# A change to a kernel

A Trainium2 kernel in Tile. Each change is traced through the code before it is run; then its result is given, and at the end why.

## The inputs

From the reference program:

~~~python
kernel_name = 'mk_prb_d2_jaxref_r8_9703f1'
~~~

The reference program's inputs, by name, type and shape:

~~~text
L0_attn_x: float32 [4, 256, 512]
L0_attn_Wq_d: float32 [512, 12]
L0_attn_bq_d: float32 [12]
L0_attn_W_qk: float32 [12, 128]
L0_attn_b_qk: float32 [128]
L0_attn_Wkv_d: float32 [512, 4]
L0_attn_bkv_d: float32 [4]
L0_attn_Wv_u: float32 [4, 512]
L0_attn_bv_u: float32 [512]
L0_attn_Wo: float32 [512, 512]
L0_attn_bo: float32 [512]
L0_ffn_W_gate: float16 [1792, 512]
L0_ffn_W_up: float16 [1792, 512]
L0_ffn_W_down: float16 [512, 1792]
L1_attn_in_proj_w: float32 [512, 2048]
L1_attn_conv_w: float32 [1024, 4]
L1_attn_conv_b: float32 [1024]
L1_attn_x_proj_w: float32 [64, 1024]
L1_attn_dt_proj_w: float32 [1024, 32]
L1_attn_dt_bias: float32 [1024]
L1_attn_A_log: float32 [1024, 16]
L1_attn_D_param: float32 [1024]
L1_attn_out_proj_w: float32 [512, 1024]
L1_attn_dt_ln_w: float32 [32]
L1_attn_B_ln_w: float32 [16]
L1_attn_C_ln_w: float32 [16]
L1_ffn_base_W: float32 [512, 512]
L1_ffn_router_W: float32 [8, 512]
L1_ffn_lora_A: float32 [8, 512, 16]
L1_ffn_lora_B: float32 [8, 16, 512]
~~~

## The kernel

This version passes the check below. Parts that the changes do not touch are left out, as marked.

~~~python
from contextlib import ExitStack
import concourse.bass as bass
import concourse.tile as tile
from concourse import mybir
from concourse._compat import with_exitstack
F16 = mybir.dt.float16
F32 = mybir.dt.float32
F32R = mybir.dt.float32r
AF = mybir.ActivationFunctionType
ALU = mybir.AluOpType
AX = mybir.AxisListType
PSUM = bass.MemoryType.PSUM
DRAM = bass.MemoryType.DRAM
P = 128
B, S, D = 4, 256, 512
T = B * S
NTB = T // P
HC = D // P
NH, KVL, QL = 32, 4, 12
M = 1792
MC = M // P
DIN, NST, KC, RK = 1024, 16, 4, 32
DC = DIN // P
NE, LR = 8, 16
NG = 4
NB = P // NG
LN_EPS = 1e-5
RMS_EPS = 1e-6
C_ID, C_REP, C_MK, C_MQ, C_REV, C_BLK, C_END = 0, 128, 256, 260, 264, 280, 344
V_CW, V_CB, V_DB, V_AL, V_D, V_END = 0, 4, 5, 6, 22, 23
# ... lines 31 to 55 left out
):
    nc = tc.nc
    mm = nc.tensor.matmul
    ctx.enter_context(tc.manual_schedule())
    keep = ctx.enter_context(tc.tile_pool(name="keep", bufs=1))
    x = keep.tile([P, NTB, D], F32, name="x")
    cst = keep.tile([P, C_END], F32, name="cst")
    def load_block(tb, eng):
        eng.dma_start(x[:, tb, :], x_d[tb * P : (tb + 1) * P, :])
    load_block(0, nc.scalar)
# ... lines 66 to 71 left out
    eps = keep.tile([P, 3], F32, name="eps")
# ... lines 73 to 76 left out
    psmm = ctx.enter_context(tc.tile_pool(name="psmm", bufs=3, space=PSUM))
    ps0 = ExitStack()
    pssc = ps0.enter_context(tc.tile_pool(name="pssc", bufs=2, space=PSUM))
    psav = ps0.enter_context(tc.tile_pool(name="psav", bufs=1, space=PSUM))
    pre = ctx.enter_context(tc.tile_pool(name="pre", bufs=1, side="right"))
    att = ExitStack()
    ap1 = att.enter_context(tc.tile_pool(name="att", bufs=1, side="right"))
    wlat = ap1.tile([P, HC, 40], F32, name="wlat")
    nc.sync.dma_start(wlat[:, :, 0:32], wlat_d[:, :, 0:32])
    nc.sync.dma_start(wlat[:, :, 32:40], wlat_d[:, :, QL : QL + 8])
    wqk = ap1.tile([QL, 1 + 2 * P], F32, name="wqk")
    nc.sync.dma_start(wqk, wqk_d)
    blat = ap1.tile([P, 3], F32, name="blat")
    nc.sync.dma_start(blat, blat_d)
    mat = l0.enter_context(tc.tile_pool(name="mat", bufs=1))
    m_att = mat.tile([P, 2, D], F32, name="m_att")
    live = {}
    fold = ExitStack()
    make = fold.enter_context(tc.tile_pool(name="fold", bufs=1))
    bo = mat.tile([1, D + P], F32, name="bo")
    idh = ident.rearrange("p (g h r) -> p g h r", g=4, h=4)
    zq = make.tile([P, 4, 4 + P], F32, name="zq")
    nc.gpsimd.memset(zq, 0.0)
    zs = make.tile([40, 4, P], F32, name="zs")
    nc.gpsimd.memset(zs, 0.0)
    zz = make.tile([40, S], F32, name="zz")
    nc.gpsimd.memset(zz, 0.0)
    selq = ap1.tile([P, 4, 4 + P], F32R, name="selq")
    selk = ap1.tile([40, 4, P], F32R, name="selk")
    ks = ap1.tile([40, S], F32R, name="ks")
    mask = ap1.tile([P, 8], F32, name="mask")
    zk = ap1.tile([P, NTB, 56], F32, name="zk")
    nc.gpsimd.memset(zk, 0.0)
    mpl2 = []
    for i in range(2):
        t = ap1.tile([P, 2, 4, 32], F32, name=f"mpl{i}")
# ... lines 113 to 133 left out
    def masks():
        nc.vector.tensor_reduce(
            mask, ident.rearrange("p (h r) -> p r h", h=4)[:, 16:24, :], AX.X, ALU.add
        )
        nc.vector.tensor_scalar_mul(mask, mask, -1.0)
    def fold_load():
        live["wvt"] = ffn.tile([P, 4, P], F32, tag="g", name="wvt", bufs=2)
        nc.sync.dma_start(live["wvt"], wvt_d)
        live["wo"] = ap1.tile([P, 4, D], F32, tag="pe", name="wo", bufs=2)
        nc.sync.dma_start(live["wo"], wo_d)
        nc.sync.dma_start(bo, bo_d)
    def fold_att(hf):
        wvt, wo = live["wvt"], live["wo"]
        pm = psmm.tile([P, D], F32, tag="mm", name="pm")
        for c in range(2):
            mm(pm, lhsT=wvt[:, 2 * hf + c, :], rhs=wo[:, 2 * hf + c, :],
               start=(c == 0), stop=(c == 1 and hf == 1))
        if hf == 0:
            mm(pm, lhsT=bo[:, D : D + P], rhs=bo[:, 0:D], start=False, stop=True)
        nc.scalar.copy(m_att[:, hf, :], pm)
    tok = {}
    def ln_begin(th):
        tok[th] = (
            ap1.tile([P, HC, 512], F32, tag="pe", name="xnT", bufs=2),
            tuple(ffn.tile([P, HC, 512], F32R, tag=f"x{n}", name=f"x{n}") for n in ("hi", "lo")),
            ap1.tile([P, 4, 2], F32, tag="ln_mv", name="mv"),
            ap1.tile([P, 4], F32, tag="ln_rs", name="rs"),
        )
    def ln_stats(th, i):
        mv = tok[th][2]
        st = ap1.tile([P, 6], F32, tag="ln_st", name="st", bufs=2)
        nc.vector.bn_stats(st, x[:, 4 * th + i, :])
        nc.vector.bn_aggr(mv[:, i, :], st)
    def ln_root(th, i, n):
        mv, rs = tok[th][2:]
        nc.scalar.activation(rs[:, i : i + n], mv[:, i : i + n, 1], AF.Sqrt, bias=eps[:, 0:1])
    def ln_scale(th, i, n):
        mv, rs = tok[th][2:]
        nc.vector.reciprocal(rs[:, i : i + n], rs[:, i : i + n])
        for k in range(i, i + n):
            xn = ap1.tile([P, D], F32, tag="ln_xn", name="xn", bufs=2)
            nc.vector.tensor_scalar(
                xn, x[:, 4 * th + k, :], mv[:, k, 0:1], rs[:, k : k + 1], ALU.subtract, ALU.mult
            )
            tok[th, k] = xn
    def ln_turn(th, i):
        xnT, (hi, lo) = tok[th][:2]
        pt = psmm.tile([P, HC, P], F32, tag="mm", name="pt")
        for hc in range(HC):
            nc.tensor.transpose(pt[:, hc, :], tok[th, i][:, hc * P : (hc + 1) * P], ident)
        w = slice(i * P, (i + 1) * P)
        nc.scalar.copy(hi[:, :, w], pt)
        nc.scalar.copy(xnT[:, :, w], pt)
        tok[th, i] = pt
    def ln_rest(th, i):
        hi, lo = tok[th][1]
        w = slice(i * P, (i + 1) * P)
        nc.vector.tensor_tensor(lo[:, :, w], tok[th, i], hi[:, :, w].bitcast(F32), ALU.subtract)
    xns, first_ln = {}, {}
    def pre_stats(i):
        if i == 0:
            first_ln["mv"] = ap1.tile([P, 4, 2], F32, tag="ln_mv", name="mv")
            first_ln["rs"] = ap1.tile([P, 4], F32, tag="ln_rs", name="rs")
        st = ap1.tile([P, 6], F32, tag="ln_st", name="st", bufs=2)
        nc.vector.bn_stats(st, x[:, i, :])
        nc.vector.bn_aggr(first_ln["mv"][:, i, :], st)
    def pre_scale():
        mv, rs = first_ln["mv"], first_ln["rs"]
        nc.scalar.activation(rs[:, 0:2], mv[:, 0:2, 1], AF.Sqrt, bias=eps[:, 0:1])
        nc.scalar.preload_act_table_set("exp_and_others")
        nc.vector.reciprocal(rs[:, 0:2], rs[:, 0:2])
        for i in range(2):
            first_ln[i] = ap1.tile([P, D], F32, tag="ln_xn", name="xn", bufs=2)
            nc.vector.tensor_scalar(
                first_ln[i], x[:, i, :], mv[:, i, 0:1], rs[:, i : i + 1], ALU.subtract, ALU.mult
            )
    def pre_turn(i):
        if i == 0:
            xns[0] = pre.tile([P, HC, S], F32, tag="xn1T", name="xn1T")
        pt = psmm.tile([P, HC, P], F32, tag="mm", name="pt")
        for hc in range(HC):
            nc.tensor.transpose(pt[:, hc, :], first_ln[i][:, hc * P : (hc + 1) * P], ident)
        nc.vector.tensor_copy(xns[0][:, :, i * P : (i + 1) * P], pt)
    qs, kms = {}, {}
    def latents(b):
        xnT = tok[b // 2][0][:, :, b % 2 * S : (b % 2 + 1) * S]
        pl = psmm.tile([P, 2, S], F32, tag="mm", name="pl")
        for hc in range(HC):
            mm(pl[:40, 0, :], lhsT=wlat[:, hc, :], rhs=xnT[:, hc, :],
               start=(hc == 0), stop=(hc == HC - 1))
        kT = ap1.tile([8, S], F32, tag="kT", name="kT")
# ... lines 225 to 227 left out
        cq = ap1.tile([P, 512], F32, tag="rd", name="cq")[:QL, 0:S]
# ... lines 229 to 231 left out
        km = ap1.tile([P, 4, S], F32R, tag="km", name="km", bufs=2)
        for h in range(2):
            p = psmm.tile([P, 2, S], F32, tag="mm", name="pkm")
# ... lines 235 to 239 left out
        pq = psmm.tile([P, 2, S], F32, tag="mm", name="pq")
        q8 = ap1.tile([P, 2, S], F32, tag="q8", name="q8")
# ... lines 242 to 249 left out
        part = [ap1.tile([P, 2, S], F32R, tag=f"q{n}", name=f"q{n}") for n in ("hi", "lo")]
        nc.scalar.copy(part[0], q8)
        nc.vector.tensor_tensor(part[1], q8, part[0].bitcast(F32), ALU.subtract)
        yield
        pz = psmm.tile([P, 2, 8], F32, tag="mm", name="pz")
# ... lines 255 to 258 left out
        qg = ap1.tile([P, 4, 2, S], F32R, tag="qg", name="qg", bufs=2)
        qs[b] = qg
        for gq in range(4):
            p = psmm.tile([P, 2, S], F32, tag="mm", name="pqg")
            for hf in range(2):
                for k in range(2):
                    mm(p[:, hf, :], lhsT=selq[:, gq, 4 - 4 * k : 4 - 4 * k + P],
                       rhs=part[k][:, hf, :], start=(k == 0), stop=(k == 1))
            (nc.scalar.copy if gq % 2 else nc.vector.tensor_copy)(qg[:, gq], p)
            yield
    def scores_max(b, j):
        gq, hf, qb = j // 4, j // 2 % 2, j % 2
        sc = pssc.tile([P, 2, 512], F32, tag="sc", name="sc")
        for hp in range(2):
            mm(sc[:, hp, :], lhsT=qs[b][:, gq, hf, qb * P : (qb + 1) * P],
               rhs=kms[b][:, 2 * hp : 2 * hp + 2, :], start=True, stop=True)
        nc.vector.tensor_reduce(
            mpl2[b % 2][:, qb, :, 16 + 2 * gq + hf].rearrange("p (a i) -> p a i", a=2),
            sc.rearrange("p a (i k) -> p a i k", i=2), AX.X, ALU.max,
        )
    def put_max(b):
        pm = psmm.tile([P, S], F32, tag="mm", name="pmT")
# ... lines 281 to 285 left out
        for gq in range(4):
            for hf in range(2):
                g = 2 * gq + hf
                q = qs[b][:, gq, hf, :]
                nc.vector.scalar_tensor_tensor(
                    q, pm, mask[:, g : g + 1], q.bitcast(F32), ALU.mult, ALU.add
                )
    avs, pes = {}, {}
    def attend(b, k, t):
        c, h4 = k // 4, k % 4
        if t == 0:
            pes[b, k] = ap1.tile([P, 4, 512], F32, tag="pe", name="pe", bufs=2)
        sc = pssc.tile([P, 2, 512], F32, tag="sc", name="scT")
        for j in range(2):
            mm(sc[:, j, :], lhsT=kms[b][:, h4, c * P : (c + 1) * P], rhs=qs[b][:, 2 * t + j],
               start=True, stop=True)
        nc.scalar.activation(pes[b, k][:, 2 * t : 2 * t + 2, :], sc, AF.Exp)
    def weigh(b, k):
        c, h4 = k // 4, k % 4
        if k == 0:
            avs[b] = psav.tile([P, 2, S], F32, tag="av", name="av")
        for gq in range(4):
            mm(avs[b][32 * gq : 32 * gq + 32].rearrange("p a b -> p (a b)"),
               lhsT=zk[:, 2 * b + c, 24 - 8 * h4 : 56 - 8 * h4], rhs=pes[b, k][:, gq, :],
               start=(c == 0 and h4 == 0), stop=(c == 1 and h4 == 3))
    def normalize(b, ff):
        o8 = ap1.tile([P, 2, S], F32, tag="q8", name="o8")
        nc.scalar.copy(o8, avs[b])
        go(ff, 3)
        pd = psmm.tile([P, 2, S], F32, tag="mm", name="pden")
        mm(pd.rearrange("p a b -> p (a b)"), lhsT=rep, rhs=o8.rearrange("p a b -> p (a b)"),
           start=True, stop=True)
        rd = ap1.tile([P, 2, S], F32, tag="rd", name="rd")
        for i in range(2):
            w = slice(i * P, (i + 1) * P)
            nc.vector.reciprocal(rd[:, :, w], pd[:, :, w])
            nc.vector.tensor_tensor(
                o8ns[b // 2][:, :, b % 2 * S + i * P : b % 2 * S + (i + 1) * P],
# ... lines 324 to 328 left out
    NW = 2 * MC
    def load_w(i):
        if i < 2 * NW:
            t = ffn.tile([P, HC, P], F32R, tag="wgu", name="wgu", bufs=4)
            nc.gpsimd.dma_start(t, wgu_d[i % NW // 2, :, i % 2])
            wgus[i] = t
    def gate_up(th):
        hi, lo = hids[th]
        xs = tok[th][1]
        for m in range(MC):
            for k in range(2):
                i = th * NW + 2 * m + k
                load_w(i + 3)
                if th == 0 and k == 0 and m % 2 == 1:
                    nc.gpsimd.dma_start(wd[:, m - 1 : m + 1, :], wd_d[:, m - 1 : m + 1, :])
                ps = psmm.tile([P, 512], F32, tag="mm", name="pg" if k == 0 else "pu")
                for hc in range(HC):
# ... lines 346 to 350 left out
                if k == 0:
                    g = ffn.tile([P, 512], F32, tag="g", name="g", bufs=2)
                    nc.scalar.activation(g, ps, AF.Tanh, scale=0.5)
                    nc.vector.scalar_tensor_tensor(g, g, 1.0, ps, ALU.add, ALU.mult)
                else:
                    nc.vector.scalar_tensor_tensor(g, g, 0.5, ps, ALU.mult, ALU.mult)
                    nc.scalar.copy(hi[:, m, :], g)
                    nc.gpsimd.tensor_tensor(lo[:, m, :], g, hi[:, m, :].bitcast(F32), ALU.subtract)
                yield
    def down(th, i):
        tb = 4 * th + i
        po = psmm.tile([P, D], F32, tag="mm", name="po")
        for hf in range(2):
            mm(po, lhsT=o8ns[th][:, hf, i * P : (i + 1) * P], rhs=m_att[:, hf, :],
               start=(hf == 0), stop=False)
        yield
        for m in range(MC):
            for j in range(2):
                mm(po, lhsT=hids[th][j][:, m, i * P : (i + 1) * P], rhs=wd[:, m, :],
                   start=False, stop=(m == MC - 1 and j == 1))
            if m < MC - 1 or th:
                yield
        if tb < 6:
            nc.vector.tensor_tensor(x[:, tb, :], x[:, tb, :], po, ALU.add)
        else:
            live["last", tb] = po
        yield
    def add_last(tb):
        nc.vector.tensor_tensor(x[:, tb, :], x[:, tb, :], live.pop(("last", tb)), ALU.add)
    def go(gen, n=1000):
        for _ in range(n):
            if next(gen, 1) == 1:
                break
    def hidden(th):
        o8ns[th] = hid.tile([P, 2, 512], F32, tag="o8n", name="o8n")
        hids[th] = tuple(
            hid.tile([P, MC, 512], F32R, tag=f"h{n}", name=f"h{n}") for n in ("hi", "lo")
        )
    def attention(b, ff, after, first, step, side=()):
# ... lines 390 to 411 left out
    ffn = att.enter_context(tc.tile_pool(name="ffn", bufs=1, side="right"))
# ... lines 413 to 431 left out
    fold_load()
    for tb in range(4, NTB):
        load_block(tb, nc.sync)
    hid = l0.enter_context(tc.tile_pool(name="hid", bufs=1))
    wd = hid.tile([P, MC, D], F32R, name="wd")
    hidden(0)
    ff = gate_up(0)
# ... lines 439 to 443 left out
    for j in range(16):
        scores_max(0, j)
        if j in (4, 8):
            fold_att(j // 8)
            go(ff, 1)
        else:
            go(ff, 2 if j % 3 else 1)
        if j % 2 == 1:
            go(second, 1)
    go(second)
    attention(0, ff, True, 8, 4)
    attention(1, ff, False, 8, 2, [(ln_begin, 1)] + [(ln_stats, 1, i) for i in range(4)]
              + [(ln_root, 1, 0, 4), (ln_scale, 1, 0, 2)])
    go(ff)
    ff = (0 for i in range(4) for _ in down(0, i))
# ... lines 459 to 478 left out
    ff = gate_up(1)
    attention(2, ff, True, 10, 4)
    attention(3, ff, False, 10, 4, [(pre_stats, 0), (pre_stats, 1), (pre_scale,), (pre_turn, 0),
                                    (pre_turn, 1)])
# ... lines 483 to 485 left out
    w1 = ctx.enter_context(tc.tile_pool(name="w1", bufs=1, side="right"))
    psx = ctx.enter_context(tc.tile_pool(name="psx", bufs=1, space=PSUM))
    psy = ctx.enter_context(tc.tile_pool(name="psy", bufs=1, space=PSUM))
    psb = ctx.enter_context(tc.tile_pool(name="psb", bufs=1, space=PSUM))
    scr = ctx.enter_context(tc.tile_pool(name="scr", bufs=4, space=DRAM))
    HALF = DC // 2
    NP = DC // 2
    NU = NST // NG
    PER = DC * NU
    xcs, nrms, dts, szs, crows = {}, {}, {}, {}, {}
    def weights(d, c0):
        t = w1.tile([P, 2, HC, P], F32, tag="w_in", name="w_in", bufs=3)
        nc.sync.dma_start(t, d[:, c0 : c0 + 2])
        return t
    w_of = {}
    t = w_of["x", 0, 0] = w1.tile([P, 2, HC, P], F32, tag="w_in", name="w_in", bufs=3)
    for i in range(2):
        nc.sync.dma_start(t[:, i], inx_d[:, i])
    vec = w1.tile([P, DC, V_END], F32, name="vec")
# ... lines 505 to 507 left out
    al = w1.tile([P, NG, DC, NST], F32, tag="u", name="al")
    xpw = w1.tile([P, DC, 64], F32, name="xpw")
    lnw = w1.tile([64, 1], F32, name="lnw")
    dtw = w1.tile([RK, DIN], F32, name="dtw")
    def load_rest():
        for n in range(NG):
            for k in range(NG):
                nc.sync.dma_start(
                    al[n * NB : (n + 1) * NB, k],
                    vec_d[k * NB : (k + 1) * NB, :, V_AL : V_AL + NST],
                )
        nc.sync.dma_start(xpw, xp_d)
        nc.sync.dma_start(lnw, lnw_d)
        nc.sync.dma_start(dtw, dtw_d)
    aneg = w1.tile([P, DC, NG, NU], F32, name="aneg")
    stack = w1.tile([P, NB], F32, name="stack")
    bcsel = w1.tile([64, 2, NU, P], F32, name="bcsel")
# ... lines 525 to 529 left out
    dgs = w1.tile([P, DC, P], F32, name="dgs")
    pads = []
    for i in range(2):
        t = w1.tile([P, 2, KC - 1 + S], F32, name=f"pad{i}")
# ... lines 534 to 536 left out
    def decay_tile(pool):
        t = pool.tile([P, NG, S], F32, name=f"decay{len(decay)}")
        nc.gpsimd.memset(t[:, :, 0:1], 0.0)
        decay.append(t)
    decay_tile(w1)
    ysum = psy.tile([P, S], F32, name="ysum")
    brow = [psb.tile([P, 2, S], F32, name=f"brow{i}") for i in range(2)]
    def odd(b):
        return act if b % 2 else w1
    def exp_set():
        nc.scalar.preload_act_table_set("natural_log_exp_and_others")
    def inv_root(out, v, e):
        nc.scalar.activation(out, v, AF.Ln, bias=e)
        nc.scalar.activation(out, out, AF.Exp, scale=-0.5)
    def norm_stats(b):
        mv = w1.tile([P, 2, 2], F32, tag="mv1", name="mv1", bufs=2)
        for i in range(2):
            st = w1.tile([P, 6], F32, tag="st1", name="st1", bufs=2)
            nc.vector.bn_stats(st, x[:, 2 * b + i, :])
            nc.vector.bn_aggr(mv[:, i, :], st)
        rs = w1.tile([P, 2], F32, tag="rsn", name="rsn", bufs=2)
        inv_root(rs, mv[:, :, 1], eps[:, 0:1])
        live["ln", b] = mv, rs
    def norm_scale(b):
        mv, rs = live["ln", b]
        sh = w1.tile([P, 2], F32, tag="sh1", name="sh1", bufs=2)
        nc.vector.scalar_tensor_tensor(sh, mv[:, :, 0], -1.0, rs, ALU.mult, ALU.mult)
        out = []
        for i in range(2):
            t = w1.tile([P, D], F32, tag="xnt", name="xnt", bufs=2)
            nc.scalar.activation(t, x[:, 2 * b + i, :], AF.Identity, bias=sh[:, i : i + 1],
                                 scale=rs[:, i : i + 1])
            out.append(t)
        live["xnt", b] = out
    def norm_turn(b, i):
        pt = psmm.tile([P, HC, P], F32, tag="mm", name="pt")
        for hc in range(HC):
            nc.tensor.transpose(pt[:, hc, :], live["xnt", b][i][:, hc * P : (hc + 1) * P], ident)
        live["pt", b, i] = pt
    act, late_w = None, {}
    def norm_copy(b, i):
        if i == 0:
            xns[b] = (act if b % 2 else pre).tile([P, HC, S], F32, tag="xn1T", name="xn1T")
        nc.scalar.copy(xns[b][:, :, i * P : (i + 1) * P], live["pt", b, i])
    def px_mm(b, p, i):
        if i == 0:
            live["px", b, p] = psmm.tile([P, 2, S], F32, tag="mm", name="px")
        w, px = w_of["x", b, p], live["px", b, p]
        for hc in range(HC):
            mm(px[:, i, :], lhsT=w[:, i, hc, :], rhs=xns[b][:, hc, :],
               start=(hc == 0), stop=(hc == HC - 1))
    def conv_in(b, p):
        px = live["px", b, p]
        if p == 0:
            xcs[b] = (act if b % 3 else w1).tile([P, DC, S], F32, tag=f"xc{b % 3}", name="xc")
        nc.scalar.copy(pads[p % 2][:, :, KC - 1 :], px)
        for i in range(2):
            v = vec[:, 2 * p + i, :]
            nc.scalar.activation(xcs[b][:, 2 * p + 1, :] if i else px[:, 0, :], px[:, i, :],
                                 AF.Identity, bias=v[:, V_CB : V_CB + 1],
                                 scale=v[:, V_CW + KC - 1 : V_CW + KC])
        tp = w1.tile([P, KC - 1, S], F32, tag="tap", name="tap")
        for k in range(KC - 1):
            nc.scalar.activation(tp[:, k, :], pads[p % 2][:, 1, k : k + S], AF.Identity,
                                 scale=vec[:, 2 * p + 1, V_CW + k : V_CW + k + 1])
        live["tap"] = tp
    def conv_taps(b, p):
        px, c = live["px", b, p], 2 * p
        for k in range(KC - 1):
            nc.vector.scalar_tensor_tensor(
                px[:, 0, :] if k < KC - 2 else xcs[b][:, c, :], pads[p % 2][:, 0, k : k + S],
                vec[:, c, V_CW + k : V_CW + k + 1], px[:, 0, :], ALU.mult, ALU.add,
            )
        xc = xcs[b][:, c + 1, :]
        for k in range(KC - 1):
            nc.gpsimd.tensor_tensor(xc, xc, live["tap"][:, k, :], ALU.add)
    def conv_silu(b, z=None):
        nc.scalar.activation(xcs[b], xcs[b], AF.Silu)
        if z is not None:
            gate_silu(*z)
        else:
            exp_set()
    def pp_mm(b, h):
        if h == 0:
            live["pp"] = psmm.tile([P, 2, S], F32, tag="mm", name="pp")
        for c in range(h * HALF, (h + 1) * HALF):
            mm(live["pp"][:64, 0, :], lhsT=xpw[:, c, :], rhs=xcs[b][:, c, :],
               start=(c == 0), stop=(c == DC - 1))
    def pp_square(b):
        pp = live["pp"]
        sq = w1.tile([64, S], F32, tag="sq", name="sq")
        nc.scalar.activation(sq, pp[:64, 0, :], AF.Square)
        mm(pp[:64, 1, :], lhsT=cst[:64, C_BLK : C_BLK + 64], rhs=sq, start=True, stop=True)
        live["rs"] = w1.tile([64, S], F32, tag="sq", name="rs1")
        inv_root(live["rs"], pp[:64, 1, :], eps[:64, 1:2])
    def pp_norm(b):
        rs = live["rs"]
        nrms[b] = w1.tile([64, S], F32, tag="nrm", name="nrm")
        nc.vector.scalar_tensor_tensor(
            nrms[b], live["pp"][:64, 0, :], lnw[:, 0:1], rs, ALU.mult, ALU.mult
        )
    def b_rows(b, i):
        for g in (2 * i, 2 * i + 1):
            mm(brow[i][:, g % 2, :], lhsT=bcsel[:, 0, g, :], rhs=nrms[b], start=True, stop=True)
    def c_rows(b, i):
        pc = psmm.tile([P, 2, S], F32, tag="mm", name="pcr")
        for j in range(2):
            mm(pc[:, j, :], lhsT=bcsel[:, 1, 2 * i + j, :], rhs=nrms[b], start=True, stop=True)
        if i == 0:
            crows[b] = odd(b).tile([P, NU, S], F32, tag="cr", name="cr")
        nc.scalar.copy(crows[b][:, 2 * i : 2 * i + 2, :], pc)
    def step_in(b, h, q, part=(0, 1)):
        if q == 0 and part[0] == 0:
            dts[b, h] = odd(h).tile([P, HALF, S], F32, tag="dt", name="dt")
            live["u"] = w1.tile([P, HALF, S], F32, tag="u", name="u")
        pd = psmm.tile([P, 2, S], F32, tag="mm", name="pdt")
        for i in part:
            c = h * HALF + 2 * q + i
            mm(pd[:, i, :], lhsT=dtw[:, c * P : (c + 1) * P], rhs=nrms[b][0:RK, :],
               start=True, stop=True)
        for i in part:
            j = 2 * q + i
            db = vec[:, h * HALF + j, V_DB : V_DB + 1]
            nc.scalar.activation(live["u"][:, j, :], pd[:, i, :], AF.Abs, bias=db)
            nc.scalar.activation(dts[b, h][:, j, :], pd[:, i, :], AF.Relu, bias=db)
    def step_exp(b, h, q=slice(0, 4)):
        if q.start == 0:
            live["lw"] = w1.tile([P, HALF, S], F32, tag="lw", name="lw")
            live["e"] = w1.tile([P, HALF, S], F32, tag="e", name="e")
        u, w, e = (live[n][:, q, :] for n in ("u", "lw", "e"))
        nc.scalar.activation(u, u, AF.Exp, scale=-1.0)
        nc.scalar.activation(w, u, AF.Identity, bias=1.0)
        nc.scalar.activation(e, w, AF.Identity, bias=eps[:, 2:3])
        nc.scalar.activation(w, w, AF.Ln)
    def step_out(b, h, q, k):
        s = slice(2 * q, 2 * q + 2)
        e, dt = live["e"][:, s, :], dts[b, h][:, s, :]
        if k == 0:
            nc.gpsimd.tensor_tensor(e, live["u"][:, s, :], e, ALU.subtract)
        elif k == 1:
            nc.gpsimd.tensor_tensor(e, e, live["lw"][:, s, :], ALU.add)
        else:
            nc.gpsimd.tensor_tensor(dt, dt, e, ALU.add)
            send("dt", b, 2 * h + q, dt)
    def step_x(b, p):
        du = w1.tile([P, 2, S], F32, tag="xnt", name="du", bufs=2)
        q = 2 * (p % (NP // 2))
        nc.gpsimd.tensor_tensor(
            du, dts[b, p // (NP // 2)][:, q : q + 2, :], xcs[b][:, 2 * p : 2 * p + 2, :], ALU.mult
        )
        send("du", b, p, du)
    def send(n, b, p, t):
        live[n, b, p] = scr.tile([2, P, S], F32, tag=n, name=f"{n}d")
        nc.sync.dma_start(live[n, b, p].rearrange("c p t -> p c t"), t)
    def spread(n, b, c):
        t = w1.tile([P, NG, S], F32, tag=f"{n}s", name=f"{n}s", bufs=2)
        src = live[n, b, c // 2][c % 2].rearrange("(k j) t -> j k t", k=NG)
        for i in range(NG):
            nc.sync.dma_start(t[i * NB : (i + 1) * NB], src)
        live[n + "s", b, c] = t
    def pz_mm(b, p, i):
        if i == 0:
            live["pz", b, p] = psmm.tile([P, 2, S], F32, tag="mm", name="pz1")
        w, pz = w_of["z", b, p], live["pz", b, p]
        for hc in range(HC):
            mm(pz[:, i, :], lhsT=w[:, i, hc, :], rhs=xns[b][:, hc, :],
               start=(hc == 0), stop=(hc == HC - 1))
    def gate_silu(b, *ps):
        for p in ps:
            szs[b, p] = act.tile([P, 2, S], F32, tag="sz", name="sz", bufs=3)
            nc.scalar.activation(szs[b, p], live["pz", b, p], AF.Silu)
        exp_set()
    lent = {
        "d": ("d", "w_in", "d", "w_in"), "h": ("w_in", "u", "w_in", "u"),
        "hc": ("w_in", "lw", "e", "lw"),
    }
    def lend(n, u):
        tag = lent[n][u]
        return w1.tile([P, NG, S], F32, tag=tag, name=n, bufs=3 if tag == "w_in" else 1)
    def decays(u):
        b, c, g = u // PER, u % PER // NU, u % NU
        if u >= len(lent["d"]):
            da = decay[u % len(decay)]
        elif lent["d"][u] == "d":
            da = decay[0]
        else:
            da = lend("d", u)
            nc.gpsimd.memset(da[:, :, 0:1], 0.0)
        live["da", u] = da
        for k in range(NG):
            nc.scalar.activation(da[:, k, 1:], live["dts", b, c][:, k, 1:], AF.Exp,
                                 scale=aneg[:, c, k, g : g + 1])
    def scan_in(u):
        b, c, g = u // PER, u % PER // NU, u % NU
        bx = psx.tile([P, NG, S], F32, tag="bx", name="bx")
        nc.vector.tensor_tensor(
            bx, brow[g // 2][:, g % 2, :].unsqueeze(1).to_broadcast([P, NG, S]), live["dus", b, c], ALU.mult
        )
        live["bx"] = bx
    def scan(u, parts=1):
        b, c, g = u // PER, u % PER // NU, u % NU
        da, bx = live.pop(("da", u)), live["bx"]
        if u < len(lent["h"]):
            h, hc = lend("h", u), lend("hc", u)
        else:
            h = act.tile([P, NG, S], F32, tag="h", name="h", bufs=2)
            hc = act.tile([P, NG, S], F32, tag="hc", name="hc", bufs=3)
        for k in range(parts):
            n = slice(k * NG // parts, (k + 1) * NG // parts)
            nc.vector.tensor_tensor_scan(
                h[:, n].rearrange("p n t -> p (n t)"), da[:, n].rearrange("p n t -> p (n t)"),
                bx[:, n].rearrange("p n t -> p (n t)"), 0.0, ALU.mult, ALU.add,
            )
            nc.gpsimd.tensor_tensor(
                hc[:, n], h[:, n],
                crows[b][:, g, :].unsqueeze(1).to_broadcast([P, NG // parts, S]), ALU.mult,
            )
        live["hc", u] = hc
    def states_sum(u):
        b, c, g = u // PER, u % PER // NU, u % NU
        hc = live.pop(("hc", u))
        if g == 0:
            mm(ysum, lhsT=dgs[:, c, :], rhs=xcs[b][:, c, :], start=True, stop=False)
        for k in range(NG):
            mm(ysum[k * NB : (k + 1) * NB, :], lhsT=stack, rhs=hc[:, k, :],
               start=False, stop=(g == NU - 1))
    def close_chunk(b, c):
        nc.vector.tensor_tensor(
            xcs[b][:, c, :], ysum, szs[b, c // 2][:, c % 2, :], ALU.mult
        )
    def router(b, i):
        if i == 0:
            live["ml"] = act.tile([P, NR, NE + P], F32, tag="ml", name="ml")
        pr = psmm.tile([P, NE + P], F32, tag="mm", name="pr")
        for hc in range(HC):
            mm(pr, lhsT=xns[b + i // 2][:, hc, i % 2 * P : (i % 2 + 1) * P], rhs=late_w["rl"][:, hc, :],
               start=(hc == 0), stop=(hc == HC - 1))
        nc.scalar.copy(live["ml"][:, i, :], pr)
    NR = 4
    m1 = w1.tile([P, NR], F32, name="m1")
    b2 = w1.tile([P, NR], F32, name="b2")
    ex = w1.tile([P, NR, NE], F32, name="ex")
    sel2 = w1.tile([P, NR, NE], F32, name="sel2")
    rev = cst[:, C_REV : C_REV + NE].unsqueeze(1).to_broadcast([P, NR, NE])
    def over(v):
        return v.unsqueeze(2).to_broadcast([P, NR, NE])
    def first_of(out, tmp, val, top):
        nc.vector.tensor_reduce(top, val, AX.X, ALU.max)
        nc.vector.tensor_tensor(tmp, val, over(top), ALU.is_equal)
        nc.vector.tensor_tensor(tmp, tmp, rev, ALU.mult)
        nc.vector.tensor_reduce(m1, tmp, AX.X, ALU.max)
        nc.vector.tensor_tensor(out, tmp, over(m1), ALU.is_equal)
    def route_exp(b):
        lg = live["ml"][:, :, 0:NE]
        nc.vector.tensor_reduce(m1, lg, AX.X, ALU.max)
        nc.vector.tensor_tensor(ex, lg, over(m1), ALU.subtract)
        nc.scalar.activation(ex, ex, AF.Exp)
    def route(b):
        w = psx.tile([P, NG, S], F32, tag="bx", name="w")
# ... lines 796 to 799 left out
        first_of(sel, sel, ex, m2)
        nc.vector.scalar_tensor_tensor(best, sel, -4.0, ex, ALU.mult, ALU.add)
        first_of(sel2, tmp, best, b2)
        nc.vector.tensor_tensor(sel, sel, sel2, ALU.add)
        nc.vector.tensor_tensor(sel, sel, ex, ALU.mult)
        nc.vector.tensor_tensor(m2, m2, b2, ALU.add)
        nc.vector.reciprocal(b2, m2)
        nc.vector.scalar_tensor_tensor(sel, sel, 2.0, over(b2), ALU.mult, ALU.mult)
        for n in range(2):
            mid = act.tile([P, 2, NE, LR], F32, tag="mid", name="mid", bufs=2)
# ... lines 810 to 815 left out
    def expert_turn(b):
        pt = psmm.tile([P, S], F32, tag="mm", name="pt1")
        for i in range(2):
            nc.tensor.transpose(
                pt[:, i * P : (i + 1) * P], live["mid", b][:, i].rearrange("p e r -> p (e r)"), ident
            )
        live["mt"] = act.tile([P, S], F32, tag="mt", name="mt")
        nc.scalar.copy(live["mt"], pt)
    def dense(b, i, k):
        if k == 0:
            live["po", b, i] = psmm.tile([P, D], F32, tag="mm", name="po1")
        for hc in (2 * k, 2 * k + 1):
            mm(live["po", b, i], lhsT=xns[b][:, hc, i * P : (i + 1) * P], rhs=late_w["bw"][:, hc, :],
               start=(hc == 0), stop=False)
    def expert_out(b, i):
        mm(live["po", b, i], lhsT=ident, rhs=x[:, 2 * b + i, :], start=False, stop=False)
        mm(live["po", b, i], lhsT=live["mt"][:, i * P : (i + 1) * P], rhs=late_w["lb"],
           start=False, stop=False)
    def out_mm(b, i, c):
        mm(live["po", b, i], lhsT=xcs[b][:, c, i * P : (i + 1) * P], rhs=late_w["ow"][:, c, :],
           start=False, stop=(c == DC - 1))
    def out_x(b, i):
        tb = 2 * b + i
        nc.scalar.copy(x[:, tb, :], live.pop(("po", b, i)))
        nc.sync.dma_start(out_d[tb * P : (tb + 1) * P, :], x[:, tb, :])
    def load_x(b, p):
        w_of["x", b, p] = weights(inx_d, 2 * p)
    def load_z(b, p):
        w_of["z", b, p] = weights(inz_d, 2 * p)
    exp_set()
    ff = (0 for i in range(4) for _ in down(1, i))
    go(ff, 9)
    for c in range(DC):
        nc.gpsimd.tensor_scalar(
            dgs[:, c, :], ident, vec[:, c, V_D : V_D + 1], 1.0, ALU.mult, ALU.mult
        )
    for p in range(NP):
# ... lines 853 to 861 left out
    px = live["px", 0, 3]
    nc.scalar.copy(pads[1][:, :, KC - 1 :], px)
    for i in range(2):
        v = vec[:, 6 + i, :]
        nc.scalar.activation(px[:, i, :], px[:, i, :], AF.Identity, bias=v[:, V_CB : V_CB + 1],
                             scale=v[:, V_CW + KC - 1 : V_CW + KC])
    for i in range(2):
        for k in range(KC - 1):
            nc.vector.scalar_tensor_tensor(
                px[:, i, :] if k < KC - 2 else xcs[0][:, 6 + i, :], pads[1][:, i, k : k + S],
                vec[:, 6 + i, V_CW + k : V_CW + k + 1], px[:, i, :], ALU.mult, ALU.add,
            )
    nc.scalar.activation(xcs[0][:, 0:6, :], xcs[0][:, 0:6, :], AF.Silu)
    nc.scalar.activation(xcs[0][:, 6:8, :], xcs[0][:, 6:8, :], AF.Silu)
    exp_set()
    sel = w1.tile([P, KC - 1, S], F32, tag="tap", name="sel").rearrange("p k t -> p (k t)")
# ... lines 878 to 881 left out
    for n in range(NG):
        w = slice(n * NB, (n + 1) * NB)
        nc.scalar.activation(
            aneg[w], al[w].rearrange("p k c (g n) -> p c k g n", n=NG)[:, :, :, :, n], AF.Exp
        )
    nc.gpsimd.tensor_scalar(aneg, aneg, -1.0, 1.0, ALU.mult, ALU.mult)
    go(ff, 8)
    pp_mm(0, 0)
# ... lines 890 to 893 left out
    for j in range(2):
        step_in(0, 0, 0, (j,))
        step_exp(0, 0, slice(j, j + 1))
    b_rows(0, 0)
    c_rows(0, 0)
    u, e, lw = live["u"], live["e"], live["lw"]
    dt = dts[0, 0]
    du = w1.tile([P, 2, S], F32, tag="xnt", name="du", bufs=2)
    for j, eng in ((0, nc.vector), (1, nc.gpsimd)):
        eng.tensor_tensor(e[:, j, :], u[:, j, :], e[:, j, :], ALU.subtract)
        eng.tensor_tensor(e[:, j, :], e[:, j, :], lw[:, j, :], ALU.add)
        eng.tensor_tensor(dt[:, j, :], dt[:, j, :], e[:, j, :], ALU.add)
        eng.tensor_tensor(du[:, j, :], dt[:, j, :], xcs[0][:, j, :], ALU.mult)
    go(ff, 9)
    pdts = psx.tile([P, NG, S], F32, tag="bx", name="pdts")
    for k in range(NG):
        mm(pdts[:, k, :], lhsT=sel[:, k * P : (k + 1) * P], rhs=dt[:, 0, :], start=True, stop=True)
    live["dts", 0, 0] = w1.tile([P, NG, S], F32, tag="dts", name="dts", bufs=2)
    live["dus", 0, 0] = w1.tile([P, NG, S], F32, tag="dus", name="dus", bufs=2)
    nc.vector.tensor_copy(live["dts", 0, 0], pdts)
    for i in range(2):
        pdu = psmm.tile([P, 2, S], F32, tag="mm", name="pdus")
        for k in range(2):
            mm(pdu[:, k, :], lhsT=sel[:, (2 * i + k) * P : (2 * i + k + 1) * P], rhs=du[:, 0, :],
               start=True, stop=True)
        nc.vector.tensor_copy(live["dus", 0, 0][:, 2 * i : 2 * i + 2, :], pdu)
    for n, t in (("dt", dt[:, 1, :]), ("du", du[:, 1, :])):
        live[n, 0, 0] = scr.tile([2, P, S], F32, tag=n, name=f"{n}d")
        nc.sync.dma_start(live[n, 0, 0][1], t)
    decays(0)
    scan_in(0)
    spread("dt", 0, 1)
    spread("du", 0, 1)
    b_rows(0, 1)
    c_rows(0, 1)
    decays(1)
    step_in(0, 0, 1)
    step_exp(0, 0, slice(2, 4))
    def open_act():
        nonlocal act
        l0.close()
        act = ctx.enter_context(tc.tile_pool(name="act", bufs=1))
        decay_tile(act)
        decay_tile(act)
        for n, shape, d in (("rl", [P, HC, NE + P], rl_d), ("bw", [P, HC, D], base_d),
                            ("lb", [P, D], lb_d), ("ow", [P, DC, D], ow_d)):
            late_w[n] = act.tile(shape, F32, name=n)
            nc.sync.dma_start(late_w[n], d)
    at, late_at = {}, {}
    def put(b, s, f, *a):
        at.setdefault(b * PER + s, []).append((f, a))
    def put_late(b, s, f, *a):
        late_at.setdefault(b * PER + s, []).append((f, a))
    for b in range(B):
        nxt = b + 1
        if b:
            put(b, 0, b_rows, b, 1)
            put(b, 0, spread, "du", b, 1)
            for c in range(DC):
                put(b, c // 2, out_mm, b - 1, 1, c)
            put(b, 3, out_x, b - 1, 1)
            put(b, 4, dense, b - 1, 0, 0)
            put(b, 5, dense, b - 1, 0, 1)
            put(b, 5, expert_out, b - 1, 0)
            for c in range(DC):
                put(b, 6 + c, out_mm, b - 1, 0, c)
            put(b, 15, out_x, b - 1, 0)
        else:
            for k in range(3):
                put(b, k, step_out, b, 0, 1, k)
            put(b, 2, step_x, b, 1)
            put(b, 1, load_z, b, 0)
            put(b, 4, load_z, b, 1)
            for p, u in ((0, 2), (1, 6)):
                for i in range(2):
                    put(b, u, pz_mm, b, p, i)
            put(b, 2, go, ff)
            put(b, 4, gate_silu, b, 0)
            put(b, 8, gate_silu, b, 1)
            put_late(b, 2, add_last, 6)
            put_late(b, 3, add_last, 7)
        if b:
            put(b, 0, gate_silu, b, 0, 1)
        o = 0 if b else 3
        put(b, 1 if b else 5, step_in, b, 1, 0)
        put(b, 2 if b else 6, step_in, b, 1, 1)
        put(b, 3 if b else 7, step_exp, b, 1)
        for q in range(2):
            for k in range(3):
                put(b, 5 + o + 3 * q + k, step_out, b, 1, q, k)
        for p in (2, 3):
            put(b, 3 * p + 2 + o, step_x, b, p)
        for c in range(2, DC):
            o = 0 if b or c < 4 else 1
            put(b, 4 * c - 6 + o, spread, "dt", b, c)
            put(b, 4 * c - 4 + o, spread, "du", b, c)
        put(b, 10, load_z, b, 2)
        put(b, 12, load_z, b, 3)
        for p, at_i, at_g in ((2, (14, 15), 16), (3, (19, 21), 23)):
            for i in range(2):
                put(b, at_i[i], pz_mm, b, p, i)
            if p == 3 or nxt == B:
                put(b, at_g, gate_silu, b, p)
        if nxt < B:
            o = 0 if b else 1
            put(b, 0 if b else 2, norm_stats, nxt)
            put(b, 2 + o, norm_scale, nxt)
            put(b, 3 + o, norm_turn, nxt, 0)
            put(b, 4 + o, norm_copy, nxt, 0)
            put(b, 4 + o, norm_turn, nxt, 1)
            put(b, 5 + o, norm_copy, nxt, 1)
            for p in range(NP):
                put(b, 2 * p if b else (5, 6, 7, 8)[p], load_x, nxt, p)
                for i in range(2):
                    put(b, 6 + o + 2 * p + i, px_mm, nxt, p, i)
                put(b, 8 + o + 2 * p, conv_in, nxt, p)
                put(b, 9 + o + 2 * p, conv_taps, nxt, p)
            put(b, 16 + o, conv_silu, nxt, (b, 2))
            put(b, 17 + o, pp_mm, nxt, 0)
            put(b, 18, pp_mm, nxt, 1)
            put(b, 19, pp_square, nxt)
            put_late(b, 20, pp_norm, nxt)
            put(b, 21, step_in, nxt, 0, 0)
            put(b, 22, step_in, nxt, 0, 1)
            put(b, 22, c_rows, nxt, 0)
            put(b, 23, step_exp, nxt, 0)
            put(b, 23, c_rows, nxt, 1)
            for q in range(2):
                for k in range(3):
                    put(b, 24 + 3 * q + k, step_out, nxt, 0, q, k)
            put(b, 27, step_x, nxt, 0)
            put(b, 27, spread, "dt", nxt, 0)
            put(b, 29, spread, "du", nxt, 0)
            put(b, 30, step_x, nxt, 1)
            put(b, 30, b_rows, nxt, 0)
            put(b, 31, spread, "dt", nxt, 1)
            put(b, 23, load_z, nxt, 0)
            put(b, 25, load_z, nxt, 1)
            for k, u in enumerate((27, 28, 29, 31)):
                put(b, u, pz_mm, nxt, k // 2, k % 2)
            if b % 2 == 0:
                for i, u in enumerate((16, 17, 18, 20)):
                    put(b, u, router, b, i)
                put(b, 22, route_exp, b)
# ... lines 1038 to 1041 left out
            put(b, 27, expert_out, b, 1)
        else:
            put(b, 12, expert_turn, b)
            put(b, 17, dense, b, 0, 0)
            put(b, 18, dense, b, 0, 1)
            put(b, 18, expert_out, b, 0)
            put(b, 20, dense, b, 1, 0)
            put(b, 21, dense, b, 1, 1)
            put(b, 21, expert_out, b, 1)
    total = B * PER
    late = []
    for u in range(total + 2):
        if u < 2:
            go(ff, 12)
        if 3 <= u < total - 2:
            decays(u + 2)
        for f, a in at.get(u, ()):
            f(*a)
        if u < total:
            if u:
                scan_in(u)
        last = u - 2
        if last >= 0 and last % NU == NU - 1:
            c = last % PER // NU
            close_chunk(last // PER, c)
            if last // PER == B - 1:
                late.append(c)
        if u < total:
            scan(u, 1 if u < total - 1 else 4)
            if u == 2:
                open_act()
            if u < 3:
                decays(u + 2)
        for f, a in late_at.get(u, ()):
            f(*a)
        if late and u >= total - PER + 22:
            c = late.pop(0)
            for i in range(2):
                out_mm(B - 1, i, c)
        if 1 <= u <= total:
            states_sum(u - 1)
    for i in range(2):
        for c in late:
            out_mm(B - 1, i, c)
        out_x(B - 1, i)
def _layout(i):
    import numpy as np
    def f32(shape):
        return np.zeros(shape, np.float32)
    def chunked(w, n=P):
        return w.reshape(-1, n, w.shape[1]).transpose(1, 0, 2)
    row = np.arange(P)
    hh, r, h4 = row // 8, row % 8, (row // 8) % 4
# ... lines 1095 to 1100 left out
    cst[:, C_REV : C_REV + 2 * NE] = np.tile(np.arange(NE, 0, -1), 2)[None, :]
    for a, z in ((0, RK), (RK, RK + NST), (RK + NST, RK + 2 * NST)):
        cst[a:z, C_BLK + a : C_BLK + z] = 1.0 / (z - a)
    wlat = f32((D, QL + P))
# ... lines 1105 to 1126 left out
    wgu = wgu.reshape(2, MC, P, HC, P).transpose(1, 4, 0, 3, 2)
    w_in = i["L1_attn_in_proj_w"].reshape(HC, P, 2, DC, P).transpose(2, 1, 3, 0, 4)
    vec = np.concatenate(
        [i["L1_attn_conv_w"], i["L1_attn_conv_b"][:, None], i["L1_attn_dt_bias"][:, None],
         i["L1_attn_A_log"], i["L1_attn_D_param"][:, None]], axis=1,
    )
    lora_a = i["L1_ffn_lora_A"].transpose(1, 0, 2).reshape(D, NE * LR)
    return {
# ... lines 1135 to 1143 left out
        "wd": chunked(i["L0_ffn_W_down"].T),
        "inx": w_in[0],
        "inz": w_in[1],
        "vec": chunked(vec),
        "xp": chunked(i["L1_attn_x_proj_w"].T),
        "dtw": i["L1_attn_dt_proj_w"].T,
        "lnw": np.concatenate(
            [i["L1_attn_dt_ln_w"], i["L1_attn_B_ln_w"], i["L1_attn_C_ln_w"]]
        )[:, None],
        "ow": chunked(i["L1_attn_out_proj_w"].T),
        "base": chunked(i["L1_ffn_base_W"].T),
        "rl": chunked(np.concatenate([i["L1_ffn_router_W"].T, lora_a], axis=1)),
        "lb": i["L1_ffn_lora_B"].reshape(NE * LR, D),
    }
def kernel(**inputs):
# ... lines 1159 to 1164 left out
    for name, a in laid.items():
        a = np.ascontiguousarray(a)
        arrays[f"in_{name}"] = a
        args.append(
            nc.dram_tensor(f"in_{name}", a.shape, mybir.dt.from_np(a.dtype), kind="ExternalInput").ap()
        )
    args.append(nc.dram_tensor("out_0", (T, D), F32, kind="ExternalOutput").ap())
# ... lines 1172 to 1176 left out
~~~

## The check

Each version is built for the chip and then run in the instruction-level simulator with its race detector on. The run must end, and the outputs must be finite and agree with the reference within bounds. A version can fail by a data race, a semaphore race, a deadlock, NaN or inf, wrong values, a read of memory that it has not written, or a refusal by the build. The simulator fills memory that was never written with NaN and refuses most reads of bytes that still belong to an earlier tile. Tile gives a tile its slot at its first write; tiles of one tag take their slots in the order in which the code first writes them, while other ready work may be reordered; a deadlock over slots is found when the kernel is built.

## Change 1, to the kernel above

~~~diff
--- before.py
+++ after.py
@@ -370,7 +370,7 @@
                    start=False, stop=(m == MC - 1 and j == 1))
             if m < MC - 1 or th:
                 yield
-        if tb < 6:
+        if tb < 5:
             nc.vector.tensor_tensor(x[:, tb, :], x[:, tb, :], po, ALU.add)
         else:
             live["last", tb] = po
@@ -668,6 +668,24 @@
         nc.scalar.activation(w, u, AF.Identity, bias=1.0)
         nc.scalar.activation(e, w, AF.Identity, bias=eps[:, 2:3])
         nc.scalar.activation(w, w, AF.Ln)
+    def one_step(c):
+        pd = psmm.tile([P, 2, S], F32, tag="mm", name="pdt")[:, 0, :]
+        mm(pd, lhsT=dtw[:, c * P : (c + 1) * P], rhs=nrms[0][0:RK, :], start=True, stop=True)
+        t = live["one"] = w1.tile([P, KC - 1, S], F32, tag="tap", name="one")
+        u, w, e = (t[:, k, :] for k in range(3))
+        db = vec[:, c, V_DB : V_DB + 1]
+        nc.scalar.activation(u, pd, AF.Abs, bias=db)
+        nc.scalar.activation(dts[0, 0][:, c, :], pd, AF.Relu, bias=db)
+        nc.scalar.activation(u, u, AF.Exp, scale=-1.0)
+        nc.scalar.activation(w, u, AF.Identity, bias=1.0)
+        nc.scalar.activation(e, w, AF.Identity, bias=eps[:, 2:3])
+        nc.scalar.activation(w, w, AF.Ln)
+    def one_out(c):
+        u, w, e = (live["one"][:, k, :] for k in range(3))
+        dt = dts[0, 0][:, c, :]
+        nc.gpsimd.tensor_tensor(e, u, e, ALU.subtract)
+        nc.gpsimd.tensor_tensor(e, e, w, ALU.add)
+        nc.gpsimd.tensor_tensor(dt, dt, e, ALU.add)
     def step_out(b, h, q, k):
         s = slice(2 * q, 2 * q + 2)
         e, dt = live["e"][:, s, :], dts[b, h][:, s, :]
@@ -707,8 +725,8 @@
             nc.scalar.activation(szs[b, p], live["pz", b, p], AF.Silu)
         exp_set()
     lent = {
-        "d": ("d", "w_in", "d", "w_in"), "h": ("w_in", "u", "w_in", "u"),
-        "hc": ("w_in", "lw", "e", "lw"),
+        "d": ("d", "w_in", "d", "w_in"), "h": ("w_in", "u", "e", "u"),
+        "hc": ("w_in", "lw", "w_in", "lw"),
     }
     def lend(n, u):
         tag = lent[n][u]
@@ -904,7 +922,7 @@
         eng.tensor_tensor(e[:, j, :], e[:, j, :], lw[:, j, :], ALU.add)
         eng.tensor_tensor(dt[:, j, :], dt[:, j, :], e[:, j, :], ALU.add)
         eng.tensor_tensor(du[:, j, :], dt[:, j, :], xcs[0][:, j, :], ALU.mult)
-    go(ff, 9)
+    go(ff, 5)
     pdts = psx.tile([P, NG, S], F32, tag="bx", name="pdts")
     for k in range(NG):
         mm(pdts[:, k, :], lhsT=sel[:, k * P : (k + 1) * P], rhs=dt[:, 0, :], start=True, stop=True)
@@ -927,8 +945,7 @@
     b_rows(0, 1)
     c_rows(0, 1)
     decays(1)
-    step_in(0, 0, 1)
-    step_exp(0, 0, slice(2, 4))
+    one_step(2)
     def open_act():
         nonlocal act
         l0.close()
@@ -937,8 +954,11 @@
         decay_tile(act)
         for n, shape, d in (("rl", [P, HC, NE + P], rl_d), ("bw", [P, HC, D], base_d),
                             ("lb", [P, D], lb_d), ("ow", [P, DC, D], ow_d)):
-            late_w[n] = act.tile(shape, F32, name=n)
-            nc.sync.dma_start(late_w[n], d)
+            late_w[n] = act.tile(shape, F32, name=n), d
+    def load_late(n):
+        t, d = late_w[n]
+        nc.sync.dma_start(t, d)
+        late_w[n] = t
     at, late_at = {}, {}
     def put(b, s, f, *a):
         at.setdefault(b * PER + s, []).append((f, a))
@@ -959,19 +979,23 @@
                 put(b, 6 + c, out_mm, b - 1, 0, c)
             put(b, 15, out_x, b - 1, 0)
         else:
-            for k in range(3):
-                put(b, k, step_out, b, 0, 1, k)
+            put(b, 1, one_out, 2)
+            put(b, 1, one_step, 3)
+            put(b, 2, one_out, 3)
+            put(b, 2, lambda: send("dt", 0, 1, dts[0, 0][:, 2:4, :]))
             put(b, 2, step_x, b, 1)
-            put(b, 1, load_z, b, 0)
+            put_late(b, 2, load_z, b, 0)
             put(b, 4, load_z, b, 1)
-            for p, u in ((0, 2), (1, 6)):
+            for k, n in enumerate(("rl", "bw", "lb", "ow")):
+                put(b, 9 + 2 * k, load_late, n)
+            for p, u in ((0, 3), (1, 6)):
                 for i in range(2):
                     put(b, u, pz_mm, b, p, i)
-            put(b, 2, go, ff)
             put(b, 4, gate_silu, b, 0)
             put(b, 8, gate_silu, b, 1)
-            put_late(b, 2, add_last, 6)
-            put_late(b, 3, add_last, 7)
+            put_late(b, 1, add_last, 5)
+            put_late(b, 3, add_last, 6)
+            put_late(b, 4, add_last, 7)
         if b:
             put(b, 0, gate_silu, b, 0, 1)
         o = 0 if b else 3
@@ -996,11 +1020,14 @@
                 put(b, at_g, gate_silu, b, p)
         if nxt < B:
             o = 0 if b else 1
-            put(b, 0 if b else 2, norm_stats, nxt)
-            put(b, 2 + o, norm_scale, nxt)
-            put(b, 3 + o, norm_turn, nxt, 0)
-            put(b, 4 + o, norm_copy, nxt, 0)
-            put(b, 4 + o, norm_turn, nxt, 1)
+            if b:
+                put(b, 0, norm_stats, nxt)
+            else:
+                put_late(b, 3, norm_stats, nxt)
+            put(b, 2 if b else 4, norm_scale, nxt)
+            put(b, 3 if b else 5, norm_turn, nxt, 0)
+            put(b, 4 if b else 6, norm_copy, nxt, 0)
+            put(b, 4 if b else 5, norm_turn, nxt, 1)
             put(b, 5 + o, norm_copy, nxt, 1)
             for p in range(NP):
                 put(b, 2 * p if b else (5, 6, 7, 8)[p], load_x, nxt, p)
@@ -1051,8 +1078,6 @@
     total = B * PER
     late = []
     for u in range(total + 2):
-        if u < 2:
-            go(ff, 12)
         if 3 <= u < total - 2:
             decays(u + 2)
         for f, a in at.get(u, ()):
@@ -1068,9 +1093,7 @@
                 late.append(c)
         if u < total:
             scan(u, 1 if u < total - 1 else 4)
-            if u == 2:
-                open_act()
-            if u < 3:
+            if u < 2:
                 decays(u + 2)
         for f, a in late_at.get(u, ()):
             f(*a)
@@ -1080,6 +1103,11 @@
                 out_mm(B - 1, i, c)
         if 1 <= u <= total:
             states_sum(u - 1)
+        if u < 3:
+            go(ff, (9, 12, 100)[u])
+        if u == 2:
+            open_act()
+            decays(4)
     for i in range(2):
         for c in late:
             out_mm(B - 1, i, c)
~~~

### Trace

1. Hunks in the diff's order.
 - `down`: `tb < 5` parks block 5's `po` (pool psmm, tag "mm", 3 slots) in `live["last", 5]`.
 - `one_step`/`one_out`: new; psmm "mm", w1 tag "tap" (one slot), `dts[0, 0]` columns 2 and 3.
 - `lent`: h of unit 2 moves from "w_in" to "e"; hc of unit 2 moves from "e" to "w_in".
 - `go(ff, 9)` becomes `go(ff, 5)`; `one_step(2)` replaces step_in/step_exp.
 - `open_act` keeps pairs; `load_late` starts the four DMAs at units 9, 11, 13, 15.
 - Unit 1 to 4 schedule: one_out, one_step, send, load_z late at 2, pz_mm(0, 0) at 3, add_last late at 1, 3, 4.
 - Norm of batch 1: stats late at 3, scale at 4, both turns at 5, both copies at 6.
 - Loop: the go calls, `open_act` and `decays(4)` move to the ends of units 0 to 2.

2. Is `("last", 5)` present when add_last(5) pops it? A `down(1, i)` gives 1 + 14 + 1 = 16 yields, so block 5 is parked at yield 32. Printed steps up to the end of unit 0 are 9 + 8 + 5 + 9 = 31. Lines 853 to 861 and 890 to 893 are left out and may add more. One more suffices; this cannot be settled from the printed lines. Blocks 6 and 7 finish by the `(9, 12, 100)[u]` of unit 2, before their pops at 3 and 4.

3. Does "tap" collide? `sel` is last read by the pdus matmuls, before `one_step(2)`. At unit 1 the list has one_out(2) and then one_step(3), so `live["one"]` is replaced only after column 2 has been consumed. The next "tap" is conv_in(1, 0) at unit 9. In one_step every element of u, w and e is written before one_out reads it, and the GpSimd operands are all SBUF. Columns 2 and 3 fit `dts[0, 0]` of shape [128, 4, 256]. Nothing is wrong here.

4. Is the data for batch 0, pair 1 sent before it is spread? Unit 2 lists one_out(3), the lambda send of `dts[0, 0][:, 2:4, :]`, step_x(0, 1), then `spread("dt", 0, 2)`. step_x sends du at 2, and du for chunk 2 is spread at 4. The names `live["dt", 0, 1]` and `live["du", 0, 1]` exist in time.

5. "w_in" slots run by hand. First writes go d1, h0, hc0, then d3 at unit 1 after scan(1), hc2 at unit 2, z(0, 0) late in 2, z(0, 1) at 4, x(1, 0..3) at 5 to 8.
 - d3's first write comes after scan(1), d1's last reader.
 - hc2's comes after the hc0 product, h0's last reader.
 - z(0, 0)'s comes after states_sum(0) at unit 1, hc0's last reader.
 - z(0, 1)'s comes after scan(3), d3's last reader.
 - x(1, 0)'s comes after states_sum(2) at unit 3, hc2's last reader.
 - x(1, 1)'s comes after the pz_mm at 3, z(0, 0)'s last reader.
 - x(1, 2) takes z(0, 1)'s after pz_mm at 6.
 - x(1, 3) follows px_mm(1, 0, 1), listed earlier in unit 8.
 Every release comes earlier in the program than its claim.

6. Tags "u", "e", "lw": the prologue's tiles are last read before the loop. h1 and h3 on "u" end by unit 3, before step_in(0, 1, 0) at 5. h2 on "e" and hc1, hc3 on "lw" end by unit 4, before step_exp at 7. No conflict.

7. Does the act pool exist at each use? `open_act()` runs at the end of unit 2, followed by `decays(4)`, which takes `decay[1]` from the new pool. gate_silu and norm_copy come at 4 and 6. `rl` is loaded at 9 and the router starts at 16; `ow` is loaded at 15 and out_mm starts in batch 1. The names are tuples only until their loads run.

8. PSUM "mm" slots in units 0 to 4. po5 may overlap po6 at unit 1 with one_step(3)'s pdt: three at most. At unit 3, po6, po7 and pz(0, 0) are live: three. add_last(6) frees one late in 3, gate_silu(0, 0) one at 4, and add_last(7) one late in 4. Entering unit 5 all three are free.

9. Unit 5: step_in(0, 1, 0) allocates a pdt, read by ACT at once. norm_turn(1, 0) allocates pt0. norm_turn(1, 1), from `put(b, 4 if b else 5, norm_turn, nxt, 1)`, allocates pt1. That is three, and only the pdt is consumed in unit 5. `put(b, 4 if b else 6, norm_copy, nxt, 0)` defers pt0's only reader to 6, and pt1's reader is at `5 + o` = 6.

10. Unit 6, in put order: pz_mm(0, 1) for i = 0 and 1, then step_in(0, 1, 1), and only later in the `nxt` section the two norm_copy calls. pz takes the pdt's slot and is held until gate_silu(0, 1) at 8. Now pt0, pt1 and pz hold all three slots.

11. Who can free a slot for step_in(0, 1, 1)'s pdt? Its first write is `mm(pd[:, i, :], lhsT=dtw...)` on TensorE, which must wait for pt0. pt0 is released by `nc.scalar.copy(xns[b]..., live["pt", b, i])` on ScalarE. In program order ScalarE meets step_in's `AF.Abs` and `AF.Relu` on that same pdt first, and those wait for the matmul. The Trainium skill's PSUM page states that the ScalarE queue is strict FIFO, so the copy cannot pass them at run time. The cycle is pdt matmul, pt0 release, ScalarE copy, ScalarE Abs, pdt matmul.

12. Did the old placement avoid this? There norm_turn 0 was at 4, norm_copy 0 then norm_turn 1 at 5, and norm_copy 1 at 6. At unit 6 only pt1, pz and the pdt were live: three. The change adds a fourth live tile.

13. Could the copy be issued ahead of the Abs? A reordering scheduler could do so, since pt0 is ready and its destination in act is free. The kernel, though, enters `tc.manual_schedule()`, and its whole schedule is hand-placed to fit three slots, which suggests that program order is kept. The exact behaviour of that mode is not printed.

14. Remaining batches: for b > 0 the turns stay at 3 and 4 and copy 0 precedes turn 1 in unit 4, so the excess occurs only in batch 0.

15. Weighing: the slot cycle at unit 6 follows from the printed order and would be found at build time. The missing-key question of step 2 is only possible, and no race or unwritten read was found. The forecast is a deadlock over the "mm" slots, with doubt left only by possible reordering on ScalarE.

Verdict before the run: it deadlocks (chance of passing: 24 in 100).

### Result

The version deadlocked.

~~~text
DeadlockException: Deadlock detected!
Tile pdt_2840 (needed by I-2841, InstMatmult from kernel.py::655) is waiting for a slot of tag 'mm' of pool 'psmm' (bufs=3); all of that tag's slots are held by pt_2803, pt_2808, pz1_2831.
Tile w_in_2911 (needed by I-2912, InstDMACopy from kernel.py::498) is waiting for a slot of tag 'w_in' (without tag= or offset=, a tile's tag is its name) of pool 'w1' (bufs=3); all of that tag's slots are held by w_in_2813, w_in_2855, w_in_2882.
If the tiles on a line above must be live at the same time, raise bufs= for their tag or give some of them another tag.
  line 1200, in kernel: with tile.TileContext(nc) as tc:
~~~

## Trying a fix

Steps 9 to 11 found this fault: pt_2803 and pt_2808 are the two turns, pz1_2831 the gate product, and pdt_2840 the fourth claim on 3 "mm" slots. The w_in_2911 line follows from it. The first turn's copy must precede unit 6, so the copy's line is moved.

~~~diff
--- before.py
+++ after.py
@@ -1027,5 +1027,5 @@
             put(b, 2 if b else 4, norm_scale, nxt)
             put(b, 3 if b else 5, norm_turn, nxt, 0)
-            put(b, 4 if b else 6, norm_copy, nxt, 0)
+            put(b, 4 if b else 5, norm_copy, nxt, 0)
             put(b, 4 if b else 5, norm_turn, nxt, 1)
             put(b, 5 + o, norm_copy, nxt, 1)
~~~

In unit 5 the copy now stands between the two turns, so unit 6 holds only the second turn, pz1 and pdt: three tiles for three slots. The target in `act` exists since unit 2. The waiting "w_in" load at unit 8 follows the last use of the first x weights, so it should clear. The missing-key doubt is gone, since the build reached scheduling. What remains is a later slot or value fault that the deadlock hid. Chance of passing: 87 in 100.

The patched version passed the check.

The run confirms that three "mm" slots suffice once the first copy is back in unit 5, and that the `w_in` wait goes with the cycle; it was not run on a chip. The patch cures the fault. It gives up only the deferral of that copy, in batch 0, to unit 6. By the same count, `put_late` at unit 5 for both copies would also free the slots before unit 6's list.

## Why change 1 failed

The deciding rule is the slot count, from `bufs=3`: a tile keeps its slot until its last reader is done, and a claim listed before that reader cannot count on the slot. Strict FIFO on ScalarE is from the Trainium skill. That program order holds under `tc.manual_schedule()` is likely, and agrees with both runs. Before the change, `norm_copy` 0 stood ahead of `norm_turn` 1 in unit 5, which left room for unit 6's claims.

On a chip. The build stops while the instructions are being ordered, so no program exists and nothing reaches a chip.

The trace in hindsight. The forecast was right, and steps 9 to 11 decided it.

Step 2 rested on left-out lines: 31 printed steps against the 32 needed. The result settles it: the build got past `add_last(5)` at unit 1 to the ordering stage, and the patched version keeps those lines. Step 13 rested on a guess about `tc.manual_schedule()`; the result shows that no reordering rescued the tiles. Step 5's last `w_in` release, the one for x(1, 3), holds only if `px_mm` can run, which fits the message's second line and the pass of the patched version.

To carry over. When a change moves a tile's first write or its last reader to another unit, list the live tiles of that tag in put order at each unit. Where a claim needs a slot, check that the freeing read waits for nothing that itself waits for the claim, in particular that it does not stand behind a reader of the new tile on its own engine's queue.
